# A change to a kernel

A Trainium2 kernel in Tile. Each change is traced through the code before it is run; then its result is given, and at the end why.

## The inputs

From the reference program:

~~~python
kernel_name = 'mk_adj_resnorm_d4_adj_256_50f818'
~~~

The reference program's inputs, by name, type and shape:

~~~text
x: float32 [32, 512, 256]
adj: float32 [32, 512, 512]
nodemask: int32 [32, 512]
L0_gnn_eps: float32 [1]
L0_gnn_W1: float32 [256, 512]
L0_gnn_b1: float32 [512]
L0_gnn_W2: float32 [512, 256]
L0_gnn_b2: float32 [256]
L1_gnn_W: float32 [256, 4, 64]
L1_gnn_a_src: float32 [4, 64]
L1_gnn_a_dst: float32 [4, 64]
L1_gnn_bias: float32 [256]
L2_gnn_Wq: float32 [256, 256]
L2_gnn_Wk: float32 [256, 256]
L2_gnn_Wv: float32 [256, 256]
L2_gnn_Wo: float32 [256, 256]
L2_gnn_bo: float32 [256]
L3_gnn_W: float32 [256, 256]
~~~

## The kernel

This version passes the check below. Parts that the changes do not touch are left out, as marked.

~~~python
import math
from contextlib import ExitStack
import concourse.bass as bass
import concourse.tile as tile
from concourse import mybir
from concourse.masks import make_identity
from concourse._compat import with_exitstack
F32 = mybir.dt.float32
I32 = mybir.dt.int32
AF = mybir.ActivationFunctionType
ALU = mybir.AluOpType
AX = mybir.AxisListType
# ... lines 13 to 16 left out
LN_EPS = 1e-5
ADJ_EPS = 1e-6
EDGE = 0.5
H1 = 4
H2 = 8
LIMIT1 = 70.0
LIMIT2 = 60.0
def row_bcast(ap, n):
    return bass.AP(tensor=ap.tensor, offset=ap.offset, ap=[[0, P], [1, n]])
class Step:
    def __init__(self, eng, us, after, emit, take, give):
        self.eng, self.us, self.after, self.emit = eng, us, after, emit
        self.take, self.give = take, give
class Plan:
    HOP = 0.08
    def __init__(self, buffers):
        self.room = {b: [0.0] * n for b, n in buffers.items()}
        self.steps = []
    def step(self, name, eng, us, after=(), take=(), give=()):
        def add(emit):
            steps = self.steps[-1]
            assert name not in steps and all(a in steps for a in after), (name, after)
            steps[name] = Step(eng, us, after, emit, take, give)
            return emit
        return add
    def start(self, s, steps, end, free):
        t = free.get(s.eng, 0.0)
        for a in s.after:
            if a not in end:
                return None
            t = max(t, end[a] + (self.HOP if steps[a].eng != s.eng else 0.0))
        for b in set(s.take):
            if len(self.room[b]) < s.take.count(b):
                return None
            t = max(t, sorted(self.room[b])[s.take.count(b) - 1] + self.HOP)
        return t
    def slacks(self, steps):
        left = {}
        for name in reversed(steps):
            left[name] = steps[name].us + left.get(name, 0.0)
            for a in steps[name].after:
                hop = self.HOP if steps[a].eng != steps[name].eng else 0.0
                left[a] = max(left.get(a, 0.0), left[name] + hop)
        return left
    def run(self, period, window):
        free = {}
        todo = [dict(steps) for steps in self.steps]
        left = [self.slacks(steps) for steps in self.steps]
        ends = [{} for _ in self.steps]
        low = 0
        while low < len(todo):
            if not todo[low]:
                low += 1
                continue
            found = []
            for g in range(low, min(low + window, len(todo))):
                for rank, (name, s) in enumerate(todo[g].items()):
                    t = self.start(s, self.steps[g], ends[g], free)
                    if t is not None:
                        found.append((t, g * period - left[g][name], g, rank, name))
            t, _, g, _, name = min(found)
            s = todo[g].pop(name)
            for b in s.take:
                self.room[b].remove(min(self.room[b]))
            free[s.eng] = ends[g][name] = t + s.us
            s.emit()
            for b in s.give:
                self.room[b].append(t + s.us)
        return ends
@with_exitstack
def fast_path(
    ctx: ExitStack,
    tc: tile.TileContext,
    x: bass.AP,
    adj: bass.AP,
    nodemask: bass.AP,
    eps0: bass.AP,
    w1: bass.AP,
    b1: bass.AP,
    w2: bass.AP,
    b2: bass.AP,
    wg: bass.AP,
    a_src: bass.AP,
    a_dst: bass.AP,
    gbias: bass.AP,
# ... lines 102 to 109 left out
):
    nc = tc.nc
    B, N, D = x.shape
    NC = N // P
# ... lines 114 to 118 left out
    QSCALE = 1.0 / math.sqrt(F2)
    VW = D + 2 * H1
    const = ctx.enter_context(tc.tile_pool(name="const", bufs=1))
    long = ctx.enter_context(tc.tile_pool(name="long", bufs=2))
    pa = ctx.enter_context(tc.tile_pool(name="pa", bufs=1))
    pb = ctx.enter_context(tc.tile_pool(name="pb", bufs=1))
    small = ctx.enter_context(tc.tile_pool(name="small", bufs=3))
# ... lines 126 to 163 left out
    for k, (name, a) in enumerate((("src", a_src), ("dst", a_dst))):
        a_bc = pa.tile([P, D], F32, tag="hT", name=f"a_{name}")
# ... lines 166 to 169 left out
        nc.vector.tensor_reduce(
            wg_sb[:, :, D + k * H1 : D + (k + 1) * H1],
            prod.rearrange("p c (h f) -> p c h f", h=H1), AX.X, ALU.add,
# ... lines 173 to 187 left out
    wsq = pa.tile([P, DC, 2 * H1], F32, tag="hT", name="wsq")
# ... lines 189 to 199 left out
    nc.vector.tensor_scalar_mul(ab_off[:, 0, :], bnd[:, 0, :], -math.sqrt(D))
    nc.vector.tensor_scalar_mul(ab_off[:, 1, :], bnd[:, 0, :], math.sqrt(D))
# ... lines 202 to 204 left out
    nc.vector.tensor_scalar_mul(lim[:, 0:2, :], lim[:, 0:2, :], math.sqrt(D) / LIMIT1)
# ... lines 206 to 211 left out
    for o in range(DC):
# ... lines 213 to 221 left out
        gg = pa.tile([P, P], F32, tag="hT", name=f"gg_{o}")
        nc.scalar.activation(gg, pg, AF.Square, accum_out=fro[:, o : o + 1])
# ... lines 224 to 226 left out
    nc.vector.tensor_reduce(fmax, pbd, AX.X, ALU.max)
# ... lines 228 to 230 left out
    nc.vector.tensor_reduce(fm, pt[:1, :], AX.X, ALU.max)
# ... lines 232 to 239 left out
    nc.vector.tensor_reduce(worst, lim.rearrange("p k h -> p (k h)"), AX.X, ALU.max)
# ... lines 241 to 243 left out
    plan = Plan({
        "x": 4, "A0": 1, "AT": 3, "A3": 1,
        "ATd": 1, "hT": 1, "h1T": 1,
        "L1": 1, "xT1": 1, "v1": 1, "wide": 5, "yT1": 1, "dT": 1, "tmp": 2,
        "L2": 1, "xT": 1, "qk": 1, "v2": 1, "z": 3, "yT": 1, "rdT": 2, "node": 1,
        "a": 2, "b": 2, "s": 1,
    })
    step = plan.step
    def prev(name, i):
        return (f"{name}{i-1}",) if i else ()
# ... lines 254 to 262 left out
    def norm_steps(t, n, after):
        @step(f"ve{n}", "dve", 0.17, after)
        def _():
            t["ve"] = small.tile([P, NC], F32, tag="ve", name=f"ve{n}_{t['g']}")
            nc.vector.tensor_scalar_add(t["ve"], t[f"mv{n}"][:, :, 1], LN_EPS)
        @step(f"dev{n}", "pool", 1.05, (f"ve{n}",))
        def _():
            t["rstd"] = small.tile([P, NC], F32, tag="rstd", name=f"rstd{n}_{t['g']}")
            nc.gpsimd.tensor_tensor(t["rstd"], t["ve"], nhalf, ALU.pow)
        for c in range(NC):
            @step(f"r{n}{c}", "dve", 0.41, (f"dev{n}",) + prev(f"r{n}", c))
            def _(c=c):
                nc.vector.tensor_scalar(
                    t["x"][:, c, :], t["x"][:, c, :], t[f"mv{n}"][:, c, 0:1], t["rstd"][:, c : c + 1],
                    op0=ALU.subtract, op1=ALU.mult,
                )
    def residual_steps(t, n, c2, after, give):
        @step(f"x{n}{c2}", "dve", 0.7, after + prev(f"x{n}", c2), give=give)
        def _(c2=c2):
            pair = t["x"][:, 2 * c2 : 2 * c2 + 2, :]
            nc.vector.tensor_add(pair, pair, t[f"py{c2}"])
            if c2 == 0:
                t[f"st{n}"], t[f"mv{n}"] = norm_tiles(f"{n}_{t['g']}")
        for j in range(2):
            @step(f"st{n}{2*c2+j}", "dve", 0.58, (f"x{n}{c2}",))
            def _(c=2 * c2 + j):
                norm_stats(t["x"], t[f"st{n}"], t[f"mv{n}"], c)
    def graph(g):
        plan.steps.append({})
        t = {"g": g}
        @step("ldx", "sp", 0.1, take=("x",))
        def _():
            t["x"] = long.tile([P, NC, D], F32, tag="x", name=f"x_{g}", bufs=4)
            nc.sync.dma_start(t["x"], x[g].rearrange("(c p) d -> p c d", p=P))
        @step("ldA", "sp", 0.1, take=("A0",))
        def _():
            t["A"] = long.tile([P, NC, N], F32, tag="A0", name=f"A_{g}", bufs=1)
            nc.sync.dma_start(t["A"], adj[g].rearrange("(c p) m -> p c m", p=P))
        @step("ld", "q0", 7.0, ("ldx", "ldA"))
        def _():
            pass
        for m in range(NC):
            @step(
                f"at{m}", "pe", 0.49, ("ld",) + prev("at", m), take=("a",) + (("AT", "ATd") if m == 0 else ()),
                give=("A0",) if m == NC - 1 else (),
            )
            def _(m=m):
                if m == 0:
                    t["AT"] = long.tile([P, NC, N], F32, tag="AT", name=f"AT_{g}", bufs=3)
                    t["ATd"] = pa.tile([P, NC, P], F32, tag="ATd", name=f"ATd_{g}")
                pt = t[f"pt{m}"] = bank_a([P, N], f"AT_t_{g}_{m}")
                for c in range(NC):
                    nc.tensor.transpose(pt[:, blk(c)], t["A"][:, c, blk(m)], ident)
            @step(f"atd{m}", "dve", 0.29, (f"at{m}",))
            def _(m=m):
                nc.vector.tensor_add(t["ATd"][:, m, :], t[f"pt{m}"][:, blk(m)], selfw)
            @step(f"ate{m}", "act", 0.6, (f"at{m}", f"atd{m}"), give=("a",))
            def _(m=m):
                nc.scalar.copy(t["AT"][:, m, :], t[f"pt{m}"])
        for d in range(DC):
            @step(
                f"h{d}", "pe", 3.5, ("ate2", "ate3") + prev("h", d), take=("a",) + (("hT",) if d == 0 else ()),
                give=("ATd",) if d == DC - 1 else (),
            )
            def _(d=d):
                if d == 0:
                    t["hT"] = pa.tile([P, DC, N], F32, tag="hT", name=f"hT_{g}")
                ph = t["ph"] = bank_a([P, N], f"hT_ps_{g}_{d}")
                parts = []
                for m in range(NC):
                    parts.append((m, t["ATd"][:, m, :], blk(m)))
                    if m > 0:
                        parts.append((m, t["AT"][:, m, : m * P], slice(0, m * P)))
                    if m < NC - 1:
                        parts.append((m, t["AT"][:, m, (m + 1) * P :], slice((m + 1) * P, N)))
                for k, (m, moving, cols) in enumerate(parts):
                    nc.tensor.matmul(
                        ph[:, cols], t["x"][:, m, blk(d)], moving,
# ... lines 341 to 344 left out
            def _(d=d):
                nc.scalar.copy(t["hT"][:, d, :], t[f"ph{d}"])
        @step("xb1", "pool", 2.4, ("h1",))
        def _():
            add_row(t["x"], b2_bc)
        for f in range(HC):
            @step(
                f"f{f}", "pe", 1.75, ("he0", "he1") + prev("f", f), take=("a",) + (("h1T",) if f == 0 else ()),
                give=("hT",) if f == HC - 1 else (),
            )
            def _(f=f):
                if f == 0:
                    t["h1T"] = pa.tile([P, HC, N], F32, tag="h1T", name=f"h1T_{g}")
                ph = t[f"pf{f}"] = bank_a([P, N], f"h1T_ps_{g}_{f}")
                for d in range(DC):
                    nc.tensor.matmul(
                        ph, w1_sb[:, d, blk(f)], t["hT"][:, d, :], start=(d == 0), stop=(d == DC - 1)
                    )
            @step(f"fe{f}", "act", 0.7, (f"f{f}",), give=("a",))
            def _(f=f):
                nc.scalar.activation(
                    t["h1T"][:, f, :], t[f"pf{f}"], AF.Relu, bias=b1_sb[:, f : f + 1]
                )
        for c2 in range(NC // 2):
            @step(
                f"y{c2}", "pe", 3.45, tuple(f"fe{f}" for f in range(HC)) + prev("y", c2), take=("a",),
                give=("h1T",) if c2 else (),
            )
            def _(c2=c2):
                py = t[f"py{c2}"] = bank_a([P, 2, D], f"y0_ps_{g}_{c2}")
                for j in range(2):
                    for f in range(HC):
                        nc.tensor.matmul(
                            py[:, j, :], t["h1T"][:, f, blk(2 * c2 + j)], w2_sb[:, f, :],
                            start=(f == 0), stop=(f == HC - 1),
                        )
            residual_steps(t, 1, c2, (f"y{c2}", "xb1"), ("a",))
        norm_steps(t, 1, tuple(f"st1{c}" for c in range(NC)))
        for d in range(DC):
            @step(
                f"xt1{d}", "pe", 0.44, tuple(f"r1{c}" for c in range(NC)) + prev("xt1", d),
                take=("a",) + (("xT1",) if d == 0 else ()),
            )
            def _(d=d):
                if d == 0:
                    t["xT"] = pa.tile([P, DC, N], F32, tag="xT", name=f"xT1_{g}")
                    t["xs"] = small.tile([P, DC], F32, tag="xs", name=f"xs_{g}")
                pt = t[f"pt{d}"] = bank_a([P, N], f"xT1_t_{g}_{d}")
                for c in range(NC):
                    nc.tensor.transpose(pt[:, blk(c)], t["x"][:, c, blk(d)], ident)
            @step(f"xe1{d}", "act", 0.8, (f"xt1{d}",), give=("a",))
            def _(d=d):
                nc.scalar.activation(
                    t["xT"][:, d, :], t[f"pt{d}"], AF.Copy, accum_out=t["xs"][:, d : d + 1]
                )
        @step("xb2", "pool", 2.4, ("xt11",))
        def _():
            add_row(t["x"], gb_bc)
        for c in range(NC):
            @step(
                f"v1{c}", "pe", 0.9, ("xe10", "xe11") + prev("v1", c), take=("a",) + (("v1",) if c == 0 else ()),
                give=("xT1",) if c == NC - 1 else (),
            )
            def _(c=c):
                if c == 0:
                    t["v"] = pa.tile([P, NC, VW], F32, tag="v", name=f"v1_{g}")
                pv = t[f"pv{c}"] = bank_a([P, VW], f"v1_ps_{g}_{c}")
                for d in range(DC):
                    nc.tensor.matmul(
                        pv, t["xT"][:, d, blk(c)], wg_sb[:, d, :], start=(d == 0), stop=(d == DC - 1)
                    )
            @step(f"ve1{c}", "act", 0.4, (f"v1{c}",), give=("a",))
            def _(c=c):
                nc.scalar.copy(t["v"][:, c, :], t[f"pv{c}"])
        @step("ab", "dve", 0.22, tuple(f"ve1{c}" for c in range(NC)))
        def _():
            ab = t["ab"] = small.tile([P, 2, H1, NC], F32, tag="ab", name=f"ab_{g}")
            nc.vector.tensor_add(
                ab.rearrange("p k h c -> p c (k h)"), t["v"][:, :, D:VW],
                ab_off.rearrange("p k h -> p (k h)")[:, None, :].to_broadcast([P, NC, 2 * H1]),
            )
        @step("R", "act", 0.2, ("ab",))
        def _():
            t["R"] = small.tile([P, H1 * NC], F32, tag="R", name=f"R_{g}")
            nc.scalar.activation(
                t["R"], t["ab"][:, 1].rearrange("p h c -> p (h c)"), AF.Exp, scale=1 - SLOPE
            )
        @step("ST", "act", 0.42, ("ab",))
        def _():
            t["S"] = small.tile([P, H1, NC], F32, tag="S", name=f"S_{g}")
            nc.scalar.activation(t["S"], t["ab"][:, 0], AF.Exp)
            t["T"] = small.tile([P, H1, NC], F32, tag="T", name=f"T_{g}")
            nc.scalar.activation(t["T"], t["ab"][:, 0], AF.Exp, scale=SLOPE)
        @step("Rt", "pe", 0.13, ("R",), take=("a",))
        def _():
            t["pr"] = bank_a([P, P], f"R_t_{g}")
            nc.tensor.transpose(t["pr"][: H1 * NC, :], t["R"], ident)
        @step("Re", "dve", 0.28, ("Rt",), give=("a",))
        def _():
            t["Rr"] = small.tile([H1 * NC, P], F32, tag="R_rows", name=f"R_rows_{g}", bufs=2)
            nc.vector.tensor_copy(t["Rr"], t["pr"][: H1 * NC, :])
        @step("Rd", "sp", 0.1, ("Re",), take=("wide", "L1"))
        def _():
            R_dram = dram.tile([H1 * NC, P], F32, tag="R_dram", name=f"R_dram_{g}")
            nc.sync.dma_start(R_dram, t["Rr"])
            R_bc = t["Rbc"] = pa.tile([P, H1, N], F32, tag="wide", name=f"R_bc_{g}", bufs=5)
            nc.sync.dma_start(R_bc.rearrange("p h n -> p (h n)"), row_bcast(R_dram, H1 * N))
        @step("Rl", "q1", 6.0, ("Rd",))
        def _():
            pass
        @step("hs", "pe", 0.81, ("xe10", "xe11"), take=("a",))
        def _():
            ph = t["phs"] = bank_a([P, DC], f"hs_ps_{g}")
            for o in range(DC):
                for d in range(DC):
                    nc.tensor.matmul(
                        ph[:, o : o + 1], wg_sb[:, d, blk(o)], t["xs"][:, d : d + 1],
                        start=(d == 0), stop=(d == DC - 1),
                    )
        @step("hse", "act", 0.2, ("hs",), give=("a",))
        def _():
            t["hs"] = small.tile([P, DC], F32, tag="hs", name=f"hs_{g}")
            nc.scalar.mul(t["hs"], t["phs"], TINY)
        for h in range(H1):
            @step(f"z{h}", "dve", 2.1, ("Rl", "ST") + prev("z", h), take=("wide",), give=("wide",) if h == H1 - 1 else ())
            def _(h=h):
                z = t[f"e{h}"] = pa.tile([P, NC, N], F32, tag="wide", name=f"z1_{g}_{h}", bufs=5)
                for c in range(NC):
                    nc.vector.tensor_scalar(
                        z[:, c, :], t["Rbc"][:, h, :], t["S"][:, h, c : c + 1], t["T"][:, h, c : c + 1],
                        op0=ALU.mult, op1=ALU.max,
                    )
            for k in range(2):
                @step(f"zm{h}{k}", "dve", 1.2, (f"z{h}",))
                def _(h=h, k=k):
                    z = t[f"e{h}"][:, 2 * k : 2 * k + 2, :]
                    nc.vector.scalar_tensor_tensor(
                        z, t["AT"][:, 2 * k : 2 * k + 2, :], EDGE, z, op0=ALU.is_gt, op1=ALU.mult
                    )
        for hp in range(H1 // 2):
            for k in range(2):
                @step(
                    f"o1{hp}{k}", "pe", 1.75,
                    tuple(f"zm{2*hp+j}{k}" for j in range(2)) + ((f"o1{hp}0",) if k else ("hse",)),
                    take=() if k else ("a",), give=("v1",) if hp and k else (),
                )
                def _(hp=hp, k=k):
                    if k == 0:
                        t[f"po{hp}"] = bank_a([P, N], f"o1_ps_{g}_{hp}")
                    po = t[f"po{hp}"]
                    for c in (2 * k, 2 * k + 1):
                        for j in range(2):
                            h = 2 * hp + j
                            nc.tensor.matmul(
                                po[j * F1 : (j + 1) * F1, :],
                                t["v"][:, c, h * F1 : (h + 1) * F1], t[f"e{h}"][:, c, :],
                                start=(c == 0), stop=(c == NC - 1),
                            )
            @step(f"oe{hp}", "act", 0.7, (f"o1{hp}1",) + prev("oe", hp), take=() if hp else ("yT1",), give=("a",))
            def _(hp=hp):
                if hp == 0:
                    t["yT"] = pa.tile([P, DC, N], F32, tag="yT", name=f"yT1_{g}")
                nc.scalar.activation(
                    t["yT"][:, hp, :], t[f"po{hp}"], AF.Identity, bias=t["hs"][:, hp : hp + 1]
                )
        for k in range(2):
            @step(
                f"d1{k}", "pe", 1.75, tuple(f"zm{h}{k}" for h in range(H1)) + (("d10",) if k else ()),
                take=() if k else ("a",), give=("wide",) * H1 + ("L1",) if k else (),
            )
            def _(k=k):
                if k == 0:
                    t["pd"] = bank_a([P, N], f"d1_ps_{g}")
                for c in (2 * k, 2 * k + 1):
                    for h in range(H1):
                        nc.tensor.matmul(
                            t["pd"][32 * h : 32 * h + 32, :], ones[:, :32], t[f"e{h}"][:, c, :],
                            start=(c == 0), stop=(c == NC - 1),
                        )
        @step("de", "act", 0.7, ("d11",), take=("dT",), give=("a",))
        def _():
            t["dT"] = pa.tile([P, N], F32, tag="dT", name=f"dT1_{g}")
            nc.scalar.activation(t["dT"], t["pd"], AF.Identity, bias=tiny_n)
            t["st2"], t["mv2"] = norm_tiles(f"2_{g}")
        for c in range(NC):
            @step(
                f"yt{c}", "pe", 0.33, ("de", "oe0", "oe1") + prev("yt", c), take=("a",),
                give=("yT1", "dT") if c == NC - 1 else (),
            )
            def _(c=c):
                pt = t[f"pt{c}"] = bank_a([P, 3, P], f"y1_t_{g}_{c}")
                nc.tensor.transpose(pt[:, 0, :], t["yT"][:, 0, blk(c)], ident)
                nc.tensor.transpose(pt[:, 1, :], t["yT"][:, 1, blk(c)], ident)
                nc.tensor.transpose(pt[:, 2, :], t["dT"][:, blk(c)], ident)
            @step(f"yn{c}", "dve", 0.6, (f"yt{c}",), take=("tmp",), give=("a",))
# ... lines 540 to 550 left out
            def _(c=c):
                xc = t["x"][:, c, :]
                nc.vector.tensor_add(xc, xc, t[f"y{c}"])
                norm_stats(t["x"], t["st2"], t["mv2"], c)
        norm_steps(t, 2, tuple(f"st2{c}" for c in range(NC)))
        def features_first(n, more=()):
            for d in range(DC):
                @step(
                    f"xt{n}{d}", "pe", 0.44, tuple(f"r{n}{c}" for c in range(NC)) + prev(f"xt{n}", d),
                    take=("b",) + (("xT",) + more if d == 0 else ()),
                )
                def _(d=d):
                    if d == 0:
                        t[f"xT{n}"] = pb.tile([P, DC, N], F32, tag="xT", name=f"xT{n}_{g}")
                    pt = t[f"pt{d}"] = bank_b([P, N], f"xT{n}_t_{g}_{d}")
                    for c in range(NC):
                        nc.tensor.transpose(pt[:, blk(c)], t["x"][:, c, blk(d)], ident)
                @step(f"xe{n}{d}", "act", 0.59, (f"xt{n}{d}",), give=("b",))
                def _(d=d):
                    nc.scalar.copy(t[f"xT{n}"][:, d, :], t[f"pt{d}"])
        features_first(2, ("L2",))
        @step("xb3", "pool", 2.4, ("xt21",))
        def _():
            add_row(t["x"], bo_bc)
        def proj(n, o, take=(), give=()):
            @step(f"{n}{o}", "pe", 1.75, ("xe20", "xe21") + prev(n, o), take=("b",) + take, give=give)
            def _():
                if o == 0:
                    t[n] = pb.tile([P, DC, N], F32, tag=f"{n}T", name=f"{n}T_{g}")
                pq = t[f"p{n}{o}"] = bank_b([P, N], f"{n}T_ps_{g}_{o}")
                for d in range(DC):
                    nc.tensor.matmul(
                        pq, wT[n][:, d, blk(o)], t["xT2"][:, d, :], start=(d == 0), stop=(d == DC - 1)
                    )
            @step(f"{n}e{o}", "act", 0.59, (f"{n}{o}",), give=("b",))
            def _():
                nc.scalar.copy(t[n][:, o, :], t[f"p{n}{o}"])
        def values(c):
            @step(f"v2{c}", "pe", 0.88, ("xe20", "xe21") + prev("v2", c), take=("b",) + (("v2",) if c == 0 else ()))
            def _():
                if c == 0:
                    t["v2"] = pb.tile([P, NC, D], F32, tag="v", name=f"v2_{g}")
# ... lines 593 to 597 left out
            @step(f"ve2{c}", "act", 0.39, (f"v2{c}",), give=("b",))
            def _():
                nc.scalar.copy(t["v2"][:, c, :], t[f"pv{c}"])
        def scores(k):
            o, c = divmod(k, NC)
            @step(
                f"s{k}", "pe", 1.06, (f"qe{o}", f"ke{o}") + prev("s", k), take=("s",),
                give=("qk",) if k == 2 * NC - 1 else (),
            )
            def _():
                ps = t["ps"] = ps_s.tile([P, 4, N], F32, tag="s", name=f"s2_{g}_{k}")
                for j in range(4):
                    hs = slice(F2 * j, F2 * (j + 1))
                    nc.tensor.matmul(
                        ps[:, j, :], t["k"][hs, o, blk(c)], t["q"][hs, o, :], start=True, stop=True
                    )
            @step(f"e{k}", "act", 1.9, (f"s{k}",), take=("z",), give=("s",))
            def _():
                z = t[f"E{k}"] = pb.tile([P, 4, N], F32, tag="z", name=f"z2_{g}_{k}", bufs=3)
                nc.scalar.activation(z, t["ps"], AF.Exp, scale=QSCALE)
            for i in range(2):
                @step(f"m{k}{i}", "dve", 1.2, (f"e{k}",) + prev(f"m{k}", i), give=("AT",) if k == 2 * NC - 1 and i else ())
                def _(i=i):
                    z = t[f"E{k}"][:, 2 * i : 2 * i + 2, :]
                    nc.vector.scalar_tensor_tensor(
                        z, t["AT"][:, c, None, :].to_broadcast([P, 2, N]), ADJ_EPS, z,
                        op0=ALU.add, op1=ALU.mult,
                    )
        def attend(k):
            o, c = divmod(k, NC)
            @step(
                f"n{k}", "pe", 1.76, (f"m{k}0", f"m{k}1") + ((f"n{k-1}",) if k else ("qe1", "ke1", "ve23")),
                take=("b", "b") if c == 0 else (),
                give=("z",) + (("v2",) if k == 2 * NC - 1 else ()),
            )
            def _():
                if c == 0:
                    t["po"] = bank_b([P, N], f"o2_ps_{g}_{o}")
                    t["pd"] = bank_b([P, N], f"d2_ps_{g}_{o}")
                for j in range(4):
                    nc.tensor.matmul(
                        t["po"][32 * j : 32 * j + 32, :],
                        t["v2"][:, c, o * P + F2 * j : o * P + F2 * (j + 1)], t[f"E{k}"][:, j, :],
                        start=(c == 0), stop=(c == NC - 1),
                    )
                for j in range(4):
                    nc.tensor.matmul(
                        t["pd"][32 * j : 32 * j + 32, :], ones[:, :32], t[f"E{k}"][:, j, :],
# ... lines 646 to 650 left out
            def _():
                t[f"rd{o}"] = pb.tile([P, N], F32, tag="rdT", name=f"rdT_{g}_{o}", bufs=2)
                nc.scalar.copy(t[f"rd{o}"], t["pd"])
            @step(f"no{o}", "act", 0.59, (f"n{k}",), take=("yT",) if o == 0 else (), give=("b",))
            def _():
                if o == 0:
                    t["yT2"] = pb.tile([P, DC, N], F32, tag="yT", name=f"yT2_{g}")
                nc.scalar.copy(t["yT2"][:, o, :], t["po"])
# ... lines 659 to 661 left out
                def _(half=half):
                    nc.vector.reciprocal(t[f"rd{o}"][:, half], t[f"rd{o}"][:, half])
            @step(f"yd{o}", "dve", 0.6, (f"rc{o}0", f"rc{o}1", f"no{o}"), give=("rdT",))
            def _():
                nc.vector.tensor_mul(t["yT2"][:, o, :], t["yT2"][:, o, :], t[f"rd{o}"])
# ... lines 667 to 669 left out
        values(0)
        values(1)
        scores(1)
        values(2)
        values(3)
# ... lines 675 to 680 left out
        for c2 in range(NC // 2):
            @step(
                f"p{c2}", "pe", 1.75, ("yd0", "yd1") + prev("p", c2), take=("b",), give=("yT", "L2") if c2 else ()
# ... lines 684 to 693 left out
        norm_steps(t, 3, tuple(f"st3{c}" for c in range(NC)))
        @step("ldA3", "sp", 0.1, ("xe21",), take=("A3", "node"))
        def _():
            t["A"] = long.tile([P, NC, N], F32, tag="A3", name=f"A3_{g}", bufs=1)
            nc.sync.dma_start(t["A"], adj[g].rearrange("(c p) m -> p c m", p=P))
            t["nm"] = pb.tile([P, N], I32, tag="nm", name=f"nm_{g}")
            nc.sync.dma_start(t["nm"], row_bcast(nodemask[g], N))
        @step("ld3", "q2", 7.0, ("ldA3",))
        def _():
            pass
        @step("node", "dve", 0.42, ("ld3",))
        def _():
            t["node"] = pb.tile([P, N], F32, tag="nonode", name=f"nonode_{g}")
            nc.vector.tensor_scalar(t["node"], t["nm"], 0.0, NEG, op0=ALU.is_equal, op1=ALU.mult)
        features_first(3)
        for o in range(DC):
            @step(f"i{o}", "pe", 1.75, ("xe30", "xe31") + prev("i", o), take=("b",) + (("yT",) if o == 0 else ()))
# ... lines 711 to 719 left out
            def _(o=o):
                nc.scalar.copy(t["iT"][:, o, :], t[f"pi{o}"])
        for c in range(NC):
            @step(
                f"t{c}", "pe", 1.75, ("ie0", "ie1") + prev("t", c), take=("s",) if c == 0 else (),
# ... lines 725 to 729 left out
                for d in range(DC):
                    nc.tensor.matmul(
                        t["ps"][:, c, :], t["iT"][:, d, blk(c)], t["xT3"][:, d, :],
                        start=(d == 0), stop=(d == DC - 1),
                    )
            @step(
                f"ta{c}", "dve", 0.69, (f"t{c}", "node") + prev("ta", c), take=("z",) if c == 0 else (),
                give=("s", "A3") if c == NC - 1 else (),
            )
            def _(c=c):
                if c == 0:
                    t["z3"] = pb.tile([P, NC, N], F32, tag="z", name=f"z3_{g}", bufs=3)
# ... lines 742 to 757 stand in the diff
                f"u{c}", "pe", 0.44, (f"te{c}", f"ta{NC-1}") + prev("u", c), take=("s",) if c == 0 else (),
                give=("z",) if c == NC - 1 else (),
            )
            def _(c=c):
                if c == 0:
                    t["pt"] = ps_s.tile([P, NC, N], F32, tag="s", name=f"eT3_t_{g}")
                for jc in range(NC):
                    nc.tensor.transpose(t["pt"][:, jc, blk(c)], t["z3"][:, c, blk(jc)], ident)
        for j2 in range(NC // 2):
            @step(
                f"ue{j2}", "act", 1.05, tuple(f"u{c}" for c in range(NC)) + prev("ue", j2),
                take=() if j2 else ("z",), give=("s",) if j2 else (),
            )
            def _(j2=j2):
                if j2 == 0:
                    t["eT"] = pb.tile([P, NC, N], F32, tag="z", name=f"eT3_{g}", bufs=3)
                js = slice(2 * j2, 2 * j2 + 2)
                nc.scalar.copy(t["eT"][:, js, :], t["pt"][:, js, :])
        @step("rd3", "dve", 0.18, tuple(f"te{c}" for c in range(NC)))
        def _():
            t["rd"] = small.tile([P, NC], F32, tag="rd3", name=f"rd3_{g}")
            nc.vector.reciprocal(t["rd"], t["den"])
            t["st4"], t["mv4"] = norm_tiles(f"4_{g}")
        for c2 in range(NC // 2):
            @step(f"w{c2}", "pe", 3.45, ("ue0", "ue1") + prev("w", c2), take=("b",), give=("z",) if c2 else ())
# ... lines 783 to 790 left out
        for c2 in range(NC // 2):
            @step(f"wx{c2}", "dve", 0.96, ("w1", "rd3") + prev("wx", c2), give=("b",))
            def _(c2=c2):
                for j in range(2):
                    c = 2 * c2 + j
                    nc.vector.scalar_tensor_tensor(
                        t["x"][:, c, :], t[f"py{c2}"][:, j, :], t["rd"][:, c : c + 1],
                        t["x"][:, c, :], op0=ALU.mult, op1=ALU.add,
                    )
            for j in range(2):
                @step(f"st4{2*c2+j}", "dve", 0.58, (f"wx{c2}",))
                def _(c=2 * c2 + j):
                    norm_stats(t["x"], t["st4"], t["mv4"], c)
        norm_steps(t, 4, tuple(f"st4{c}" for c in range(NC)))
        @step("out", "sp", 0.1, tuple(f"r4{c}" for c in range(NC)))
        def _():
            nc.sync.dma_start(out[g].rearrange("(c p) d -> p c d", p=P), t["x"])
        @step("outl", "q3", 3.0, ("out",), give=("x",))
        def _():
            pass
    for g in range(B):
        graph(g)
    with tc.manual_schedule():
        plan.run(40.0, 4)
@with_exitstack
def general_path(
    ctx: ExitStack,
    tc: tile.TileContext,
    x: bass.AP,
    adj: bass.AP,
    nodemask: bass.AP,
    eps0: bass.AP,
    w1: bass.AP,
    b1: bass.AP,
    w2: bass.AP,
    b2: bass.AP,
    wg: bass.AP,
    a_src: bass.AP,
    a_dst: bass.AP,
    gbias: bass.AP,
# ... lines 831 to 837 left out
):
    nc = tc.nc
    B, N, D = x.shape
    NC = N // P
# ... lines 842 to 846 left out
    QSCALE = 1.0 / math.sqrt(F2)
    const = ctx.enter_context(tc.tile_pool(name="const", bufs=1))
    big = ctx.enter_context(tc.tile_pool(name="big", bufs=2))
    wide = ctx.enter_context(tc.tile_pool(name="wide", bufs=5))
    mid = ctx.enter_context(tc.tile_pool(name="mid", bufs=2))
    small = ctx.enter_context(tc.tile_pool(name="small", bufs=3))
# ... lines 853 to 890 left out
    for name, a in (("src", a_src), ("dst", a_dst)):
# ... lines 892 to 897 left out
        nc.vector.tensor_reduce(
            wa[name], prod.rearrange("p c (h f) -> p c h f", h=H1), AX.X, ALU.add
# ... lines 900 to 968 left out
    def transposed(e, g, name, weight=None):
        r = big.tile([P, NC, N], F32, tag="pT", name=f"{name}_{g}")
        for jc in range(NC):
# ... lines 972 to 976 left out
            else:
                nc.vector.scalar_tensor_tensor(
                    r[:, jc, :], weight[:, jc, :], ADJ_EPS, pt, op0=ALU.add, op1=ALU.mult
# ... lines 980 to 992 left out
    with tc.For_i(0, B, 1) as gi:
# ... lines 994 to 1000 left out
        AT = big.tile([P, NC, N], F32, tag="AT", name=f"AT_{g}")
        for m in range(NC):
# ... lines 1003 to 1005 left out
            nc.scalar.copy(AT[:, m, :], pt)
# ... lines 1007 to 1011 left out
        hT = mid.tile([P, DC, N], F32, tag="r", name=f"hT_{g}", bufs=3)
        for d in range(DC):
            ph = m_bank([P, N], f"hT_ps_{g}_{d}")
            for m in range(NC):
                nc.tensor.matmul(ph, xg[:, m, blk(d)], AT[:, m, :], start=(m == 0), stop=False)
# ... lines 1017 to 1020 left out
            nc.scalar.copy(hT[:, d, :], ph)
        h1T = wide.tile([P, HC, N], F32, tag="wide", name=f"h1T_{g}")
        for f in range(HC):
            ph = m_bank([P, N], f"h1T_ps_{g}_{f}")
            for d in range(DC):
                nc.tensor.matmul(
                    ph, w1_sb[:, d, blk(f)], hT[:, d, :], start=(d == 0), stop=(d == DC - 1)
                )
            nc.scalar.activation(h1T[:, f, :], ph, AF.Relu, bias=b1_sb[:, f : f + 1])
# ... lines 1030 to 1053 left out
        def weights1(hp):
            ps = s_banks(f"esrc_{g}_{hp}")
            for j in range(2):
                for d in range(DC):
                    nc.tensor.matmul(
                        ps[:, j, :], wsrc_bc[:, d, 2 * hp + j, :], xT[:, d, :],
# ... lines 1060 to 1062 left out
            for j in range(2):
                h = 2 * hp + j
                z = wide.tile([P, NC, N], F32, tag="wide", name=f"z1_{g}_{h}")
                for c in range(NC):
                    nc.vector.scalar_tensor_tensor(
                        z[:, c, :], ps[:, j, :], edst[:, c, h : h + 1], noedge[:, c, :],
                        op0=ALU.add, op1=ALU.add,
                    )
                nc.vector.scalar_tensor_tensor(z, z, SLOPE, z, op0=ALU.mult, op1=ALU.max)
                nmax = small.tile([P, NC], F32, tag="nmax", name=f"nmax1_{g}_{h}")
                nc.vector.tensor_reduce(nmax, z, AX.X, ALU.max, negate=True)
                for c in range(NC):
                    nc.scalar.activation(
                        z[:, c, :], z[:, c, :], AF.Exp, bias=nmax[:, c : c + 1]
                    )
                e.append(z)
            return e
        e = weights1(0)
        for hp in range(H1 // 2):
            ahead = weights1(hp + 1) if hp + 1 < H1 // 2 else None
            for j in range(2):
                h = 2 * hp + j
                eT = transposed(e[j], f"{g}_{h}", "eT1")
                attend(eT, v, h, F1, y, f"{g}_{h}", "o1")
# ... lines 1087 to 1103 left out
        v = project(xT, wT["v"], g, "v2", H2, F2)
        y = mid.tile([P, NC, H2, F2], F32, tag="y", name=f"y2_{g}")
        def weights2(hp):
            e = [
                wide.tile([P, NC, N], F32, tag="wide", name=f"e2_{g}_{2 * hp + j}")
                for j in range(2)
            ]
            for c in range(NC):
                ps = s_banks(f"s2_{g}_{hp}_{c}")
                for j in range(2):
                    o, p0 = divmod((2 * hp + j) * F2, P)
# ... lines 1115 to 1120 left out
                nmax = small.tile([P, 2], F32, tag="nmax", name=f"nmax2_{g}_{hp}_{c}")
                nc.vector.tensor_reduce(nmax, ps, AX.X, ALU.max, negate=True)
                nms = small.tile([P, 2], F32, tag="nms", name=f"nms2_{g}_{hp}_{c}")
                nc.vector.tensor_scalar_mul(nms, nmax, QSCALE)
                for j in range(2):
                    nc.scalar.activation(
                        e[j][:, c, :], ps[:, j, :], AF.Exp, bias=nms[:, j : j + 1], scale=QSCALE
# ... lines 1128 to 1130 left out
        for hp in range(H2 // 2):
            ahead = weights2(hp + 1) if hp + 1 < H2 // 2 else None
            for j in range(2):
                h = 2 * hp + j
                eT = transposed(e[j], f"{g}_{h}", "eT2", weight=AT)
# ... lines 1136 to 1158 left out
        z = wide.tile([P, NC, N], F32, tag="wide", name=f"z3_{g}")
# ... lines 1160 to 1170 left out
        nmax = small.tile([P, NC], F32, tag="nmax", name=f"nmax3_{g}")
        nc.vector.tensor_reduce(nmax, z, AX.X, ALU.max, negate=True)
        den = small.tile([P, NC], F32, tag="den", name=f"den3_{g}")
        for c in range(NC):
            nc.scalar.activation(
                z[:, c, :], z[:, c, :], AF.Exp, bias=nmax[:, c : c + 1],
                accum_out=den[:, c : c + 1],
            )
        rd = small.tile([P, NC], F32, tag="rd3", name=f"rd3_{g}")
        nc.vector.reciprocal(rd, den)
        eT = transposed(z, g, "eT3")
        r = mid.tile([P, NC, D], F32, tag="r", name=f"r3_{g}", bufs=3)
        for c2 in range(NC // 2):
# ... lines 1184 to 1190 left out
            for j in range(2):
                c = 2 * c2 + j
                nc.vector.scalar_tensor_tensor(
                    r[:, c, :], py[:, j, :], rd[:, c : c + 1], xc[:, c, :],
                    op0=ALU.mult, op1=ALU.add,
# ... lines 1196 to 1215 left out
def kernel(**inputs):
# ... lines 1217 to 1223 left out
    for name in _INS:
        a = _np.ascontiguousarray(inputs[name])
        arrays[f"in_{name}_dram"] = a
        args.append(nc.dram_tensor(f"in_{name}_dram", a.shape, _mybir.dt.from_np(a.dtype), kind="ExternalInput").ap())
    for i, (shape, dtype) in enumerate(_OUTS):
        dt = _mybir.dt.from_np(_np.dtype(dtype))
        args.append(nc.dram_tensor(f"out_{i}_dram", shape, dt, kind="ExternalOutput").ap())
# ... lines 1231 to 1233 left out
    got = tuple(r.results[0][f"out_{i}_dram"] for i in range(len(_OUTS)))
    return got[0]
~~~

## The check

Each version is built for the chip and then run in the instruction-level simulator with its race detector on. The run must end, and the outputs must be finite and agree with the reference within bounds. A version can fail by a data race, a semaphore race, a deadlock, NaN or inf, wrong values, a read of memory that it has not written, or a refusal by the build. The simulator fills memory that was never written with NaN and refuses most reads of bytes that still belong to an earlier tile. Tile gives a tile its slot at its first write; tiles of one tag take their slots in the order in which the code first writes them, while other ready work may be reordered; a deadlock over slots is found when the kernel is built.

## Change 1, to the kernel above

~~~diff
--- before.py
+++ after.py
@@ -742,16 +742,19 @@
                     t["nmax"] = small.tile([P, NC], F32, tag="nmax", name=f"nmax3_{g}")
                     t["den"] = small.tile([P, NC], F32, tag="den", name=f"den3_{g}")
                 nc.vector.tensor_mul(t["z3"][:, c, :], t["ps"][:, c, :], t["A"][:, c, :])
-            @step(f"tb{c}", "dve", 1.37, (f"ta{c}",) + prev("tb", c), give=("node",) if c == NC - 1 else ())
+            @step(f"tb{c}", "dve", 0.7, (f"ta{c}",) + prev("tb", c), give=("node",) if c == NC - 1 else ())
             def _(c=c):
                 z = t["z3"][:, c, :]
-                nc.vector.tensor_add(z, z, t["node"])
-                nc.vector.tensor_reduce(t["nmax"][:, c : c + 1], z, AX.X, ALU.max, negate=True)
+                nc.vector.tensor_tensor_reduce(
+                    z, z, t["node"], -1.0, 3e38, op0=ALU.add, op1=ALU.min,
+                    accum_out=t["nmax"][:, c : c + 1],
+                )
             @step(f"te{c}", "act", 0.91, (f"tb{c}",))
             def _(c=c):
                 z = t["z3"][:, c, :]
                 nc.scalar.activation(
-                    z, z, AF.Exp, bias=t["nmax"][:, c : c + 1], accum_out=t["den"][:, c : c + 1]
+                    z, z, AF.Exp, bias=t["nmax"][:, c : c + 1], scale=-1.0,
+                    accum_out=t["den"][:, c : c + 1],
                 )
         for c in range(NC):
             @step(
~~~

### Trace

1. The diff, line by line.
- `tb{c}` cost 1.37 becomes 0.7. This touches only `Plan`'s emit order; `after`, `take` and `give` stay.
- `tensor_add` and `tensor_reduce` become one `tensor_tensor_reduce` on VectorE: output `z3[:, c, :]` (tag "z", [P, N] fp32), inputs `z` and `t["node"]` (tag "nonode"), scalars -1.0 and 3e38, accumulator output `nmax[:, c:c+1]`.
- `te{c}` gains `scale=-1.0`; its bias `nmax` and accumulator `den` stay.
- No pool, PSUM bank or semaphore is added.

2. Old arithmetic. Call s = `ps*A + node`. z = s, nmax = -max(s), and `te` gives exp(s - max s).

3. New arithmetic. The builder's signature is not printed, and the Trainium skill does not describe this call. The call's form reads as out = (in0 op0 in1) × -1.0, accumulator = op1 over the row, seeded with 3e38.
- z = -s, and nmax = min(3e38, min(-s)) = -max(s), the same value as before.
- The Trainium skill, ScalarE: Activation LUTs, states that the engine computes func(scale × in + bias) with one fused rounding. So `te` gives exp(-1·(-s) + (-max s)) = exp(s - max s).
- Example row s = (2, 5, NEG): z = (-2, -5, |NEG|), nmax = -5, arguments (-3, 0, about NEG), results as in step 2.
- Negation is exact in fp32, so no rounding is added.

4. Does the seed win the minimum? 3e38 is below the fp32 maximum of about 3.4e38, so it is finite. A row with one unmasked column has a -s of ordinary size, far under the seed. `NEG` is defined in left-out lines. In a fully masked row every -s is near |NEG|; the seed would matter only for |NEG| above 3e38. Under the reading of step 3 the exponent stays at or below 0 and `den` is at least 1, so `reciprocal(t["rd"], t["den"])` is finite.

5. Does anything else read the negated z? The readers of `z3` after `tb{c}` are `te{c}` and `u{c}`. `te{c}` overwrites `z3[:, c, :]` in place, and `u{c}` lists `te{c}` in `after`. Trip c=0: `ta0` allocates `z3`, `nmax`, `den` and writes row block 0; `tb0` writes block 0 and `nmax[:, 0:1]`; `te0` reads both. Trips c=1, 2 and the last, c=3, touch only their own block and column. `rd3` follows all four `te`. The transposes therefore see exponentials only.

6. Operands. Both tensor inputs are fp32 SBUF tiles of P partitions starting at partition 0. The quadrant hang in the Trainium skill, VectorE: DVE Perf Modes, needs two SBUF inputs starting in different quadrants; these start in the same one. Output equals input 0 exactly, same offsets. The accumulator target is an fp32 [P, 1] column. The budget is two streams and two immediates. No printed line uses this builder, so its acceptance of add with min and of this argument order is not shown; that stays an open risk of refusal.

7. Accumulator state. The same page describes an op with accumulator output as a main instruction followed by an accumulator read. Each call carries its own seed 3e38, so under step 3's reading column c does not inherit column c-1's minimum. `nmax[:, c:c+1]` is written by `tb{c}` before `te{c}` reads it as bias; `after=(f"tb{c}",)` fixes the emit order and Tile places the cross-engine wait. The removed `tensor_reduce` took only its read of z with it.

8. Does the shorter cost reorder emission into a slot deadlock or a stale handle?
- "z" (bufs=3), "s", "node", "A3" are counted by `take`/`give` against `Plan` room, and `start` returns None when room is short, whatever the times.
- `give=("node",)` remains on `tb3`, the last reader of `nonode`, and `tb` is chained by `prev`; `ldA3` of the next graph takes "node" only afterwards.
- `nmax` and `den` sit in `small` (bufs=3) without a token. Graph g+1's `ta0` needs `node`, hence `ldA3`, hence graph g's `tb3`. Three slots give two graphs of margin for `te` and `rd3`, against a shift of 4 × 0.67 = 2.7 µs in a period of 40.
- Shared keys: `t["ps"]` is rewritten at `t0`, and "s" has room 1 until `ta3`. `t["A"]` and `t["rd"]` keep their chains. The change moves no key relative to its reader.

9. Weighing. No fault follows from the printed lines. The algebra matches exactly, tokens are unchanged, and no space grows. What remains possible is a refusal of the call, or a different meaning of the two scalars giving wrong values or inf. The riskiest new access is the accumulator write to `nmax[:, c:c+1]` read as bias, closed by `te{c}` following `tb{c}` and by `scale=-1.0` undoing the sign. The forecast is a pass.

Verdict before the run: it passes the check (chance of passing: 77 in 100).

### Result

The version read memory that it had not written, or went out of bounds.

~~~text
RuntimeError: Attempt to read data for sbuf tensor ATd_3_1335 (id: 179) accessed memory that's potentially conflicting with
  - ATd_2_491 (line 312, id: 79)
~~~

## Trying a fix

The message says a read of ATd_3_1335 (id 179) met bytes still held by ATd_2_491, whose own numbers are line 312 and id 79. "ATd" has one slot. `h{d}` reads all NC blocks of `ATd` and `AT`, yet waits only for `ate2` and `ate3`. `ate{m}` and `atd{m}` are not chained over m. Two "a" banks let `at2` and `at3` proceed once `ate0` or `ate1` is emitted, so the other may lag. Nothing follows `ate0` or `ate1`, so `slacks` ranks them and their `atd` late on a busy VectorE. The new 0.7 of `tb{c}` shifted that race: `h0` was emitted before one block of ATd_3 was written. The repair must make `h{d}` wait for every `ate{m}`. `n0` names only `ve23`, but its two "b" tokens cover the others.

~~~diff
--- before.py
+++ after.py
@@ -322,5 +322,6 @@
         for d in range(DC):
             @step(
-                f"h{d}", "pe", 3.5, ("ate2", "ate3") + prev("h", d), take=("a",) + (("hT",) if d == 0 else ()),
+                f"h{d}", "pe", 3.5, tuple(f"ate{m}" for m in range(NC)) + prev("h", d),
+                take=("a",) + (("hT",) if d == 0 else ()),
                 give=("ATd",) if d == DC - 1 else (),
             )
~~~

Each `ate{m}` already waits for its `atd{m}`, so `h0` now follows every write of `ATd` and `AT`, and the "ATd" token returns only after those. The four steps need nothing that `h0` holds, so no token deadlock arises, and no space grows. The altered slacks reorder other emissions, which could expose another early give. The meaning of the scalars in `tensor_tensor_reduce` also remains unproved by a finished run. A pass is likelier. Chance of passing: 80 in 100.

The patched version passed the check.

The pass confirms the cause and, for this input, the reading of the two scalars in step 3; the patched version was not run on a chip. The patch cures the fault: every writer of the blocks that `h{d}` reads is now emitted first. The order that it forbids, `h0` ahead of a late `ate0` or `ate1`, was never a correct one, since `h0` reads all the blocks. One more place to mend: `o111` gives "v1" without following `o101`, which reads `t["v"]`.

## Why change 1 failed

The deciding rule comes from the code: `start` enforces only `after` and tokens, and Tile takes dependencies from emit order, so a read emitted first does not wait for its writer. Before the change the same line stood, protected only by its modelled timings. A chip would be harmed: the matmul would use the previous graph's block.

The trace in hindsight. Step 8 asked whether the shorter cost could reorder emission, then looked only at tags near the edit and closed with "The change moves no key relative to its reader". It set only "a shift of 4 × 0.67 = 2.7 µs" against its margin. The product (2.68) is right, but it is no bound: `min(found)` picks greedily over a window of 4 graphs that share "dve", so an order that nothing forces can flip.

No step visited `h{d}`. Comparing `("ate2", "ate3")` with the loop `for m in range(NC)` that fills `parts` shows m=0 and m=1 uncovered, and the count for "a" covers only one of them. Step 9's "No fault follows from the printed lines" is false for that reason.

Of the risks named in steps 6 and 9, refusal did not arise, since the error is a read refused in the simulator, after the build. Wrong values did not arise either: the patched version keeps the call and its outputs agreed with the reference. Step 9's list of what "remains possible" was too short, since it left out the emit order.

To carry over. When a kernel emits instructions from its own cost-driven scheduler, an edit to one step's cost can reorder steps anywhere in the schedule. Check for every step, not only those near the edit, that `after` and the tokens force all writers of the slices it reads to be emitted first, and that a step which gives a tile's token comes after every reader of that tile.
